# A change to a kernel

A Trainium2 kernel in raw Bass. Each change is traced through the code before it is run; then its result is given, and at the end why.

## The inputs

From the reference program:

~~~python
kernel_name = 'mk_adaln_ffn_d2_seqx_r4_6e709a'
~~~

The reference program's inputs, by name, type and shape:

~~~text
x: float32 [4, 512, 512]
fside_BxSxS_0: float32 [4, 512, 512]
cond_512: float32 [4, 128]
L0_cond_w: float32 [512]
L0_cond_u: float32 [512]
L0_ffn_router_w: float32 [512, 8]
L0_ffn_gate_w: float32 [8, 512, 512]
L0_ffn_up_w: float32 [8, 512, 512]
L0_ffn_down_w: float32 [8, 512, 512]
L0_ffn_shared_gate_w: float32 [512, 512]
L0_ffn_shared_up_w: float32 [512, 512]
L0_ffn_shared_down_w: float32 [512, 512]
L1_cond_w: float32 [512]
L1_cond_u: float32 [512]
L1_ffn_w1: float32 [2048, 512]
L1_ffn_w2: float32 [512, 2048]
~~~

## The kernel

This version passes the check below. Parts that the changes do not touch are left out, as marked.

~~~python
from contextlib import ExitStack
import concourse.bass as bass
from concourse import mybir
F32 = mybir.dt.float32
BF16 = mybir.dt.bfloat16
I32 = mybir.dt.int32
U32 = mybir.dt.uint32
ALU = mybir.AluOpType
ACT = mybir.ActivationFunctionType
AX = mybir.AxisListType
P = 128
EXP30 = 10686474581524.463
MAGIC = 12582912.0
EPS = 1e-5
class Steps:
    def __init__(self, eng, sem):
        self.eng, self.sem, self.base, self.n = eng, sem, 0, 0
    def mark(self, ins):
        self.n += 1
        ins.then_inc(self.sem, 1)
    def settle(self):
        self.eng.wait_ge(self.sem, self.base + self.n)
# ... lines 23 to 28 left out
def build(nc, x, fside, cond, w0, u0, router_w, gate_w, up_w, down_w, sh_gate, sh_up, sh_down,
          w1c, u1c, w1, w2, out, slot_rows, slot_out):
    B, T, C = x.shape
    TD = cond.shape[1]
    E = router_w.shape[1]
    F = gate_w.shape[2]
    FF = w1.shape[0]
    KC = C // P
    KF = F // P
    KG = FF // P
    TQ = T // P
    NT = B * TQ
    NCH = B * KC
    NS = NT + E - 1
    STEPS_A = 26
    NU = 2 * NT
    WE = 3 * KC * F
    assert C == F == T == 512 and TQ == 4 and KC == 4
# ... lines 47 to 49 left out
    rows_v = slot_rows.rearrange("(s p) c -> s p c", p=P)
# ... lines 51 to 53 left out
    def ytok_tiles(z):
        b, c = (z - 6) // 4, (z - 6) % 4
        if b == B - 1:
            return range(4 * b, 4 * b + 4) if c == 0 else ()
        return [4 * b + q for q in ((), (0,), (1, 2), (3,))[c]]
    def w1_unit(u, v):
        return (u, u % 2, 16 * (u // 2 + 1), 0, v, 0)
    def w2_unit(i, c):
        if c < 0:
# ... lines 63 to 69 stand in the diff
    def unit_rows(unit):
        u, a, loads, j, r, c = unit
        return w2_v[bass.ds(r, 1), :, c * 512:(c + 1) * 512].rearrange("o p f -> (o p) f") if j else w1_v[r]
    with ExitStack() as ctx:
        def sb(name, shape, dt=F32):
            return ctx.enter_context(nc.sbuf_tensor(name, shape, dt))
        def sem(name):
            return ctx.enter_context(nc.semaphore(name))
        resid = sb("resid", [P, NT * C])
        ytok = sb("ytok", [P, NT * C])
        r1tok = ytok
# ... lines 81 to 89 left out
        fk = sb("fk", [P, 2, TQ, P])
        xk = sb("xk", [P, 2, TQ, P])
# ... lines 92 to 109 left out
        xe = work[:, 0:2, :]
        xeT = work[:, 7:9, :].rearrange("p a (k t) -> p a k t", k=KC)
# ... lines 112 to 114 left out
        ident = sb("ident", [P, P])
# ... lines 116 to 121 left out
        sign_e = sb("sign_e", [P, E])
        par = sb("par", [P, 4, KC])
        cnd = den[:, 0, :].rearrange("p (b t) -> p b t", b=B)
        tf = sb("tf", [P, B])
        dhalf = sb("dhalf", [P, B])
        osh = sb("osh", [P, B])
        ew = sb("ew", [P, 2, KC])
        dec = sb("dec", [P, 2, KC, B])
        rw = sb("rw", [P, KC, E])
        lgT = work[0:E, 7, :]
        lg = sb("lg", [P, NT, E])
        score = sb("score", [P, NT])
        rt = num[:, :, :].rearrange("p a (k t) -> p (a k) t", t=NT * E)
# ... lines 135 to 143 left out
        wq = sb("wq", [P, 2, 8])
        sc = sb("sc", [P, 2, 16])
        rsc = sb("rsc", [P, NT])
        bank = [ctx.enter_context(nc.psum_tensor(f"bank{i}", [P, 512], F32)) for i in range(8)]
# ... lines 148 to 153 stand in the diff
        s_ws = [sem("s_ws0"), sem("s_ws1")]
        s_wsh = sem("s_wsh")
        s_resid = sem("s_resid")
        s_zero = sem("s_zero")
# ... lines 158 to 169 left out
        s_lgmm = sem("s_lgmm")
        s_lgT = sem("s_lgT")
        s_lgtr = sem("s_lgtr")
        s_lg = sem("s_lg")
        s_ytr = sem("s_ytr")
        s_ytok = sem("s_ytok")
# ... lines 176 to 189 left out
        s_scat = sem("s_scat")
# ... lines 191 to 196 left out
        s_xe = [sem("s_xe0"), sem("s_xe1")]
        s_xetr = sem("s_xetr")
        s_xeT = sem("s_xeT")
        s_eg = sem("s_eg")
        s_eu = sem("s_eu")
# ... lines 202 to 215 left out
        s_t1 = sem("s_t1")
# ... lines 217 to 222 left out
        s_y1 = sem("s_y1")
# ... lines 224 to 235 left out
        N_CONST = 13
# ... lines 237 to 239 left out
        t1 = late(8, 2).rearrange("p (a c) -> p a c", a=2)
# ... lines 241 to 244 left out
        q2T = late(15, 2).bitcast(BF16).rearrange("p (g t) -> p g t", g=KG)
        fin = late(17, 2).rearrange("p (a c) -> p a c", a=2)
        HPS = bank[0:4]
# ... lines 248 to 253 stand in the diff
        def unit_bank(unit):
            u, a = unit[0:2]
            free = isinstance(u, int) and not NU // 4 <= u < 3 * NU // 4
            return (KPS if free and a == 0 else MPS)[:, 0:256].bitcast(BF16)
        def route_1(dve, st, v_):
            def one(ins):
                st.mark(ins)
                st.settle()
            t_e = [P, NT, E]
            f = lambda k: rt[:, k, :].rearrange("p (t e) -> p t e", e=E)
            dve.wait_ge(s_lg, B)
            v_.tensor_reduce(score[:], lg[:, :, :], AX.X, ALU.max).then_inc(s_score, 1)
            dve.wait_ge(s_score, 1)
            st.mark(v_.tensor_tensor(out=f(0), in0=lg[:, :, :], in1=score[:].unsqueeze(2).to_broadcast(t_e),
                                     op=ALU.is_equal))
            st.settle()
            one(v_.tensor_tensor(out=f(1), in0=f(0), in1=iota_e[:].unsqueeze(1).to_broadcast(t_e),
                                 op=ALU.mult))
            one(v_.tensor_reduce(rs[:, 0, 0:NT], f(1), AX.X, ALU.min))
            v_.tensor_tensor(out=f(5), in0=iota_e[:].unsqueeze(1).to_broadcast(t_e),
                             in1=rs[:, 0, 0:NT].unsqueeze(2).to_broadcast(t_e),
                             op=ALU.is_equal).then_inc(s_oh, 1)
        def route_2(dve, st, v_):
            def one(ins):
                st.mark(ins)
                st.settle()
            e_t = [P, E, NT]
# ... lines 281 to 290 left out
            one(v_.tensor_reduce(r(1), g(3), AX.X, ALU.add))
            one(v_.tensor_tensor_scan(r(2), ones[:, 0:E], r(1), 0.0, ALU.mult, ALU.add))
            one(v_.tensor_tensor(out=r(3), in0=r(2), in1=r(1), op=ALU.subtract))
            one(v_.scalar_tensor_tensor(out=r(4), in0=r(3), scalar=float(P), in1=g(2)[:, :, 0],
                                        op0=ALU.mult, op1=ALU.subtract))
            one(v_.tensor_tensor(out=g(4), in0=g(2), in1=r(4).unsqueeze(2).to_broadcast(e_t), op=ALU.add))
            one(v_.tensor_tensor(out=f(1), in0=rt[:, 4, :].rearrange("p (e t) -> p t e", e=E),
                                 in1=MPS[:, 128:256].rearrange("p (t e) -> p t e", e=E), op=ALU.add))
            one(v_.tensor_tensor(out=f(3), in0=f(1), in1=f(5), op=ALU.mult))
            one(v_.tensor_reduce(r(5, NT), f(3), AX.X, ALU.add))
            v_.tensor_copy(pos[:], r(5, NT)).then_inc(s_pos, 1)
            ends = rs[0:1, 2, 0:E - 1].unsqueeze(1).to_broadcast([1, 24, E - 1])
            one(v_.tensor_tensor(out=cmp3[:, 0, :, 0:E - 1],
                                 in0=iota_s[0:1, :].unsqueeze(2).to_broadcast([1, 24, E - 1]),
                                 in1=ends, op=ALU.is_ge))
            one(v_.tensor_tensor(out=cmp3[:, 1, :, 0:E - 1], in0=cmp3[:, 0, :, 0:E - 1],
                                 in1=sign_e[0:1, 0:E - 1].unsqueeze(1).to_broadcast([1, 24, E - 1]),
                                 op=ALU.mult))
            one(v_.tensor_reduce(tabf[:, 0:2, 0:24], cmp3[:, :, :, 0:E - 1], AX.X, ALU.add))
            st.mark(v_.tensor_scalar(tabi[:, 0, 0:24], tabf[:, 0, 0:24], 48.0, 48.0, ALU.mult, ALU.add))
            st.mark(v_.tensor_scalar(tabi[:, 1, 0:24], tabf[:, 1, 0:24], float(WE), None, ALU.mult))
            st.mark(v_.tensor_scalar(tabi[:, 2, 0:E], rs[0:1, 2, 0:E], 1.0, None, ALU.add))
            st.settle()
            dve.sem_inc(s_tab, 1)
        block = ctx.enter_context(nc.Block())
        @block.sync
# ... lines 317 to 327 stand in the diff
                    b, c = m // KC, m % KC
                    if m >= 2:
                        sp.wait_ge(s_ktr, m - 1)
                        sp.wait_ge(s_xtr, m - 1)
                    sp.dma_start(fk[:, m % 2], f_v[b, :, :, c * P:(c + 1) * P]).then_inc(s_f[m % 2], 16)
                    sp.dma_start(xk[:, m % 2], x_v[b, :, :, c * P:(c + 1) * P]).then_inc(s_x[m % 2], 16)
                for j, src in enumerate((w1_v[n], w2_v[n // 4, :, (n % 4) * 512:(n % 4 + 1) * 512])):
                    if n >= 1:
                        sp.wait_ge(s_stat, 2 * (n - 1) + j + 1)
                    sp.dma_start(wstat_in[:, j], src).then_inc(s_ws[j], 16)
                if n == 0:
                    for j, src in enumerate((sh_gate, sh_up, sh_down)):
                        sp.dma_start(wsh[:, j], src.rearrange("(k p) f -> p k f", p=P)).then_inc(s_wsh, 16)
                if n == 2:
                    for b in range(B):
                        sp.dma_start(resid[:, b * TQ * C:(b + 1) * TQ * C].rearrange("p (q c) -> p q c", q=TQ),
                                     x_v[b]).then_inc(s_resid, 16)
                if n == 3:
                    sp.wait_ge(s_const, N_CONST)
                if n >= 3 and n < 3 + 12:
                    for s in range(2 * (n - 3), 2 * (n - 3) + 2):
                        sp.dma_start(rows_v[s], zero).then_inc(s_zero, 16)
            for e in range(E):
                dst = wexp[:, (e % 2) * WE:(e % 2 + 1) * WE].rearrange("p (m k f) -> p m k f", m=3, k=KC)
                if e == 1:
                    for m in (NCH, NCH + 1):
                        sp.wait_ge(s_ktr, m - 1)
                        sp.dma_start(fk[:, m % 2], f_v[0, :, :, m % KC * P:(m % KC + 1) * P]
                                     ).then_inc(s_f[m % 2], 16)
                    sp.wait_ge(s_y, NCH)
                    for u in range(8):
                        if u >= 2:
                            sp.wait_ge(s_tern, u - 1)
                        sp.dma_start(wraw[:, u % 2], w1_v[u]).then_inc(s_wr[u % 2], 16)
                    sp.wait_ge(s_down, NT)
                if e == 2:
                    sp.wait_ge(s_tab, 1)
                if e >= 2:
                    tiles = sp.value_load(tabi[0:1, 2, e - 2:e - 1], min_val=1, max_val=NS + 1)
                    sp.wait_ge(s_eo, tiles)
                for j, src in enumerate((gate_w, up_w, down_w)):
                    sp.dma_start(dst[:, j], src[e].rearrange("(k p) f -> p k f", p=P)).then_inc(s_wl, 16)
                sp.wait_ge(s_wl, 48 * (e + 1))
            with sp.Fori(0, NT // 2) as i:
                for a in range(2):
                    sp.wait_ge(s_fin, i * 2 + (a + 2))
                    sp.dma_start(out_v[bass.ds(i * 2 + a, 1)].rearrange("o p c -> (o p) c"),
                                 fin[:, a]).then_inc(s_store[a], 16)
            for a in range(2):
                sp.wait_ge(s_store[a], 16 * (NT // 2 + 1))
        @block.gpsimd
        def _(pool):
            st = Steps(pool, s_gstep)
            g = nc.gpsimd
            g.memset(ident[:], 0.0).then_inc(s_const, 1)
            g.memset(ones[:], 1.0).then_inc(s_const, 1)
            g.memset(bwd_n[:, T:T + 1], 0.0).then_inc(s_const, 1)
            g.memset(bwd_d[:, T:T + 1], 0.0).then_inc(s_const, 1)
            g.memset(zero, 0.0).then_inc(s_const, 1)
            pool.wait_ge(s_const, 5)
            g.affine_select(out=ident[:], in_=ident[:], compare_op=ALU.not_equal, fill=1.0, base=0,
                            pattern=[[-1, P]], channel_multiplier=1).then_inc(s_const, 1)
            g.affine_select(out=upper, in_=ones[:], compare_op=ALU.is_gt, fill=0.0, base=0,
                            pattern=[[1, P]], channel_multiplier=-1).then_inc(s_const, 1)
            g.iota(iota_e[:], pattern=[[1, E]], base=-E, channel_multiplier=0,
                   allow_small_or_imprecise_dtypes=True).then_inc(s_const, 1)
            g.iota(iota_j[:], pattern=[[P, NT]], base=0, channel_multiplier=0,
                   allow_small_or_imprecise_dtypes=True).then_inc(s_const, 1)
            g.iota(iota_s[:], pattern=[[1, 24]], base=0, channel_multiplier=0,
                   allow_small_or_imprecise_dtypes=True).then_inc(s_const, 1)
            g.iota(sign_e[:], pattern=[[0, E // 2], [-2, 2]], base=1, channel_multiplier=0,
                   allow_small_or_imprecise_dtypes=True).then_inc(s_const, 1)
            g.memset(magic[:], MAGIC).then_inc(s_const, 1)
            pool.wait_ge(s_const, 6)
            g.tensor_copy(identb[:], ident[:]).then_inc(s_const, 1)
            def products(n, p):
                pool.wait_ge(s_kexp, n + 1)
                g.tensor_tensor(out=ekv[:, p], in0=kk[:, p, 0], in1=ksb[:, p], op=ALU.mult).then_inc(s_pre, 1)
                pool.wait_ge(s_pre, n + 1)
                st.mark(g.tensor_tensor(out=ksb[:, p], in0=kk[:, p, 1], in1=ksb[:, p], op=ALU.mult))
            def sums(n, p):
                pool.wait_ge(s_comb, n + 1)
                st.settle()
                st.mark(g.tensor_tensor(out=den[:, p], in0=den[:, p], in1=kk[:, p, 1], op=ALU.add))
                st.settle()
                g.tensor_tensor(out=num[:, p], in0=num[:, p], in1=ksb[:, p], op=ALU.add).then_inc(s_nd, 1)
            for z in range(STEPS_A):
                if 1 <= z <= NCH:
# ... lines 416 to 425 stand in the diff
                                             ytok[:, t * C:(t + 1) * C], None).then_inc(s_scat, 16)
                if z >= 10:
                    m = z - 10
                    pool.wait_ge(s_dn, m + 1)
                    pool.wait_ge(s_resid, 16 * B)
                    g.tensor_tensor(out=resid[:, m * C:(m + 1) * C], in0=resid[:, m * C:(m + 1) * C],
                                    in1=dn_sb, op=ALU.add).then_inc(s_res, 1)
# ... lines 433 to 445 left out
            for t in range(NT + 4):
                if t < NT:
                    g.indirect_dma_start(resid[:, t * C:(t + 1) * C], None, slot_out[:, :],
                                         bass.IndirectOffsetOnAxis(ap=pos[:, t:t + 1], axis=0),
                                         compute_op=ALU.add).then_inc(s_mo[t % 4], 16)
# ... lines 451 to 460 stand in the diff
        @block.scalar
# ... lines 462 to 474 stand in the diff
                    act.wait_ge(s_nd, n - 1)
                a_(ksb[:, p], KPS[:, :], ACT.Copy).then_inc(s_kcopy, 1)
            def k_exp(n, p):
                act.wait_ge(s_ukc, n + 1)
                a_(kk[:, p], kk[:, p], ACT.Exp).then_inc(s_kexp, 1)
            def r_out(n, b, c):
                act.wait_ge(s_rtr, n - (NCH - 1))
                act.wait_ge(s_scat, 16 * NT)
                a_(r1tok[:, bass.ds(b * (TQ * C), TQ * C)].rearrange("p (q c) -> p q c", q=TQ)
                   [:, :, c * P:(c + 1) * P], YPS[:, :].rearrange("p (q c) -> p q c", q=TQ),
                   ACT.Copy).then_inc(s_rev, 1)
            def x_tanh(n):
# ... lines 487 to 489 left out
                a_(tx[:, n % 2], XPS[:, :], ACT.Tanh, scale=0.5).then_inc(s_tx, 1)
            def unit_round(unit):
                u, a, loads, j = unit[0:4]
                act.wait_ge(s_rms, 1)
                act.wait_ge(s_wr[a], loads)
                a_(wraw[:, a], wraw[:, a], ACT.Identity, scale=wq[:, j, 4:5], bias=magic[:, 0:1]
                   ).then_inc(s_wrnd, 1)
            def unit_load(unit):
# ... lines 498 to 528 stand in the diff
                        act.wait_ge(s_ws[j], 16 * (n + 1))
                        if n or j:
                            act.wait_ge(s_stat, 2 * n + j)
                        a_(junk, wstat_in[:, j], ACT.Square,
                           accum_out=wstat[:, j, n:n + 1]).then_inc(s_stat, 1)
                    x_tanh(n)
                if z == 18:
                    act.wait_ge(s_oh, 1)
# ... lines 537 to 558 stand in the diff
                a_(gtanh, GPS[:, :], ACT.Tanh, scale=0.5).then_inc(s_et, 1)
            def he_copy(s):
                act.wait_ge(s_ehtr, s + 2)
                act.wait_ge(s_eo, s + 1)
                a_(heT.rearrange("p k t -> p (k t)"), LPS[:, :], ACT.Copy).then_inc(s_ehT, 1)
            def o_copy(s, p, k):
                act.wait_ge(s_eo, s + 2)
                act.wait_ge(s_ost[p], k * 16 + 16)
                a_(oE[:, p], DPS[:, :], ACT.Copy).then_inc(s_oe, 1)
# ... lines 568 to 582 stand in the diff
                    n, b, c = chunk
                    if not isinstance(n, int) or n >= NCH + 2:
                        act.wait_ge(s_ktr, n - 1)
                        act.dma_start(fk[:, p], f_v[bass.ds(b, 1), :, :, c * P:(c + 1) * P
                                                    ].rearrange("o p q c -> (o p) q c")).then_inc(s_f[p], 16)
                for unit in units:
                    unit_load(unit)
                if fetch:
                    xe_load(s + 2, p)
# ... lines 592 to 595 left out
                if ratio:
                    r_out(*ratio)
                he_copy(s)
                if chunk:
                    k_copy(n, p)
                if fetch:
                    xe_copy(s + 2, p)
                for unit in units:
                    unit_round(unit)
# ... lines 605 to 620 left out
            def tanh_1(t, a):
                act.wait_ge(s_x1, t + 1)
                if not isinstance(t, int) or t >= 2:
                    act.wait_ge(s_y1, t - 1)
                a_(t1[:, a], resid[:, bass.ds(t * C, C)], ACT.Tanh, scale=0.5).then_inc(s_t1, 1)
            def q1T_copy(t, a):
                act.wait_ge(s_q1tr, t + 2)
                act.wait_ge(s_hh, t * 4 + 4)
                a_(q1T[:, a].rearrange("p k t -> p (k t)"), QPS[:, 0:512], ACT.Copy).then_inc(s_q1T, 1)
            def gelu(t, a, j):
                act.wait_ge(s_q2, t * 2 + 1)
                act.wait_ge(s_hh, t * 4 + (j + 9))
                a_(gel[:, a, j * 512:(j + 1) * 512], HPS[j][:, :], ACT.Gelu,
                   scale=sc[:, a, 4:5]).then_inc(s_gelu, 1)
            def scale_2(t, a):
                act.wait_ge(s_amax, t + 1)
                for h in range(2):
                    a_(gel[:, a, h * 1024:(h + 1) * 1024], gel[:, a, h * 1024:(h + 1) * 1024], ACT.Identity,
                       scale=sc[:, a, 6:7], bias=magic[:, 0:1]).then_inc(s_rnd, 1)
            def q2T_half(t):
                act.wait_ge(s_q2tr, t + 2)
                act.wait_ge(s_out, t + 1)
                a_(q2T[:, 0:8].rearrange("p g t -> p (g t)"), TPS[0], ACT.Copy).then_inc(s_q2Ta, 1)
# ... lines 644 to 668 left out
        def _(pe):
            pe.sem_inc(s_xetr, 2)
            pe.sem_inc(s_eu, 2)
# ... lines 672 to 674 left out
            pe.wait_ge(s_const, N_CONST)
            mm, tr = nc.tensor.matmul, nc.tensor.transpose
            def four(out, src, idt, done):
                for q in range(4):
                    last = tr(out[:, q * P:(q + 1) * P], src(q), idt)
                last.then_inc(done, 1)
            def k_tr(n, p, count):
                pe.wait_ge(s_f[p], count)
                if not isinstance(n, int) or n >= 1:
                    pe.wait_ge(s_kcopy, n)
                four(KPS, lambda q: fk[:, p, q, :], ident[:], s_ktr)
            def r_tr(n, p):
                pe.wait_ge(s_y, n + 1)
                if not isinstance(n, int):
# ... lines 689 to 691 left out
                four(YPS, lambda q: num[:, p, q * P:(q + 1) * P], ident[:], s_rtr)
            def w_tr(unit):
                u = unit[0]
                pe.wait_ge(s_tern, u + 1)
# ... lines 696 to 701 stand in the diff
                if shared:
# ... lines 703 to 709 stand in the diff
                            last = mm(LPS[0:E, :], rw[:, k, :], yb[:, k, :], start=k == 0, stop=k == KC - 1)
                        last.then_inc(s_lgmm, 1)
                    pe.wait_ge(s_wsh, 48)
                    if z > 6:
                        pe.wait_ge(s_gt, z - 6)
                    for k in range(KC):
                        last = mm(GPS[:, :], wsh[:, 0, k, c * P:(c + 1) * P], yb[:, k, :],
                                  start=k == 0, stop=k == KC - 1)
# ... lines 718 to 723 stand in the diff
                    if m:
                        pe.wait_ge(s_dn, m)
                    for j in range(KF):
                        last = mm(DPS[:, :], shT[:, m // 4 % 2, j, m % 4 * P:(m % 4 + 1) * P], wsh[:, 2, j, :],
                                  start=j == 0, stop=j == KF - 1)
                    last.then_inc(s_down, 1)
                if z < NCH:
# ... lines 731 to 733 left out
                    four(XPS, lambda q: xk[:, z % 2, q, :], ident[:], s_xtr)
                if shared:
                    if z > 6:
                        pe.wait_ge(s_h, z - 6)
                    for k in range(KC):
                        last = mm(UPS[:, :], wsh[:, 1, k, c * P:(c + 1) * P], yb[:, k, :],
                                  start=k == 0, stop=k == KC - 1)
                    last.then_inc(s_u, 1)
                    if c == 0:
                        pe.wait_ge(s_lgT, b + 1)
                        if b:
                            pe.wait_ge(s_lg, b)
                        for q in range(4):
# ... lines 747 to 755 stand in the diff
                    mm(MPS[:, 256:384], ones[:], rt[:, 5, :], start=True, stop=True).then_inc(s_cum, 1)
# ... lines 757 to 769 stand in the diff
                for k in range(KC):
                    last = mm(ps[:, :], xeT[:, p, k, :], wexp[:, bass.ds(at + (m_ * KC + k) * F, F)],
                              start=k == 0, stop=k == KC - 1)
                last.then_inc(done, 1)
            def e_gate(s, p):
                loads = pe.value_load(tabi[0:1, 0, bass.ds(s, 1)], min_val=48, max_val=48 * E)
                at = e_weights(s)
                pe.wait_ge(s_wl, loads)
                pe.wait_ge(s_xeT, s + 1)
                pe.wait_ge(s_gt, s + NT)
                e_product(0, GPS, s_eg, at, p)
            def e_up(s, p):
                at = e_weights(s)
                pe.wait_ge(s_eh, s + 1)
                e_product(1, UPS, s_eu, at, p)
            def e_h(s, p):
                pe.wait_ge(s_eh, s + 2)
                pe.wait_ge(s_ehT, s + 1)
                four(LPS, lambda q: hE[p][:, q * P:(q + 1) * P], ident[:], s_ehtr)
            def e_down(s):
                at = e_weights(s)
                pe.wait_ge(s_ehT, s + 2)
                pe.wait_ge(s_oe, s + 1)
                for j in range(KF):
                    last = mm(DPS[:, :], heT[:, j, :], wexp[:, bass.ds(at + (2 * KC + j) * F, F)],
# ... lines 795 to 804 stand in the diff
                    e_gate(s + 1, 1 - p)
                if ratio is not None:
                    r_tr(*ratio)
# ... lines 808 to 810 left out
                if fetch:
                    e_in(s + 2, p, k + 1)
                for unit in units:
                    w_tr(unit)
# ... lines 815 to 855 left out
            def step_1(t, a):
                at = lambda m: not isinstance(t, int) or 0 <= t + m < NT
# ... lines 858 to 875 left out
        def _(dve):
            st = Steps(dve, s_vstep)
            v_ = nc.vector
            for s_, k in ((s_q1tr, 1), (s_q1T, 1), (s_hh, 8), (s_gelu, 4), (s_q2, 4),
# ... lines 880 to 896 stand in the diff
                v_.tensor_scalar(kk[:, p, 1], ksb[:, p], par[:, 2 * l + 1, c:c + 1], 30.0,
                                 ALU.add, ALU.min).then_inc(s_ukc, 1)
            def scans(n, p, l, c, b):
                dve.wait_ge(s_pre, n + 1)
                if not isinstance(n, int) or n >= 1:
                    dve.wait_ge(s_comb, n)
                if not isinstance(n, int) or n >= 2:
                    dve.wait_ge(s_y, n - 1)
                if not isinstance(n, int) or n >= NCH + 2:
                    dve.wait_ge(s_rtr, n - (NCH + 1))
                d1 = dec[:, l, c, bass.ds(b, 1)]
                d = d1.to_broadcast([P, T])
                for sums_, bwd, src in ((den, bwd_d, kk[:, p, 0]), (num, bwd_n, ekv[:, p])):
                    st.mark(v_.tensor_tensor_scan(sums_[:, p], d, src, 0.0, ALU.mult, ALU.add))
                    st.mark(v_.tensor_tensor_scan(bwd[:, 0:T][:, ::-1], d, src[:, ::-1], 0.0,
                                                  ALU.mult, ALU.add))
                st.settle()
                st.mark(v_.scalar_tensor_tensor(out=den[:, p], in0=bwd_d[:, 1:T + 1], scalar=d1,
                                                in1=den[:, p], op0=ALU.mult, op1=ALU.add))
                st.settle()
                v_.scalar_tensor_tensor(out=num[:, p], in0=bwd_n[:, 1:T + 1], scalar=d1,
                                        in1=num[:, p], op0=ALU.mult, op1=ALU.add).then_inc(s_comb, 1)
            def ratio(n, p, l, b):
                dve.wait_ge(s_nd, n + 1)
                st.mark(v_.tensor_scalar(den[:, p], den[:, p], 1e-8, None, ALU.max))
                st.settle()
                st.mark(v_.reciprocal(den[:, p], den[:, p]))
                st.settle()
                o = osh[:, bass.ds(b, 1)]
                ins = v_.scalar_tensor_tensor(out=num[:, p], in0=num[:, p], scalar=o, in1=den[:, p],
                                              op0=ALU.mult, op1=ALU.mult)
                if l:
                    ins.then_inc(s_y, 1)
                    return
                st.mark(ins)
                st.settle()
                dve.wait_ge(s_tx, n + 1)
                if b >= 2:
                    dve.wait_ge(s_ytr, 4 * (b - 1))
                v_.scalar_tensor_tensor(out=y0T[:, b % 2, n % KC, :], in0=tx[:, p], scalar=1.0, in1=num[:, p],
                                        op0=ALU.add, op1=ALU.mult).then_inc(s_y, 1)
            def tern(unit):
                u, a = unit[0:2]
                dve.wait_ge(s_wrnd, u + 1)
                if not isinstance(u, int) or u >= 2:
                    dve.wait_ge(s_wtr, u - 1)
                v_.tensor_scalar(unit_tern(unit), wraw[:, a], MAGIC, 1.0, ALU.subtract, ALU.min
                                 ).then_inc(s_tern, 1)
            def w_out(unit):
                u, a, loads, j, r, c = unit
                dve.wait_ge(s_wtr, u + 1)
                dst = w2T[:, c * 4:(c + 1) * 4, bass.ds(r * P, P)] if j else w1T[:, :, r * P:(r + 1) * P]
                v_.tensor_scalar(dst, unit_bank(unit).rearrange("p (k t) -> p k t", k=4), -1.0, None, ALU.max
                                 ).then_inc(s_wT, 1)
            def gate_t(count, tanh_done, h_done, before):
                dve.wait_ge(tanh_done, count)
                if not isinstance(before, int) or before > 0:
# ... lines 954 to 968 stand in the diff
                    dve.wait_ge(s_u, z - 5)
                    if b >= 2:
                        dve.wait_ge(s_down, 4 * (b - 1))
                    v_.scalar_tensor_tensor(out=shT[:, b % 2, c, :], in0=gt1, scalar=0.5, in1=UPS[:, :],
                                            op0=ALU.mult, op1=ALU.mult).then_inc(s_h, 1)
                    if c == 0:
                        dve.wait_ge(s_lgtr, b + 1)
                        v_.tensor_copy(lg[:, 4 * b:4 * b + 4, :].rearrange("p t e -> p (t e)"),
                                       MPS[:, 0:4 * E]).then_inc(s_lg, 1)
# ... lines 978 to 980 left out
                if z == 18:
                    v_.tensor_reduce(wsum[:], wstat[:, :, :], AX.X, ALU.add).then_inc(s_wsum, 1)
                if z == 19:
                    dve.wait_ge(s_wtot, 1)
                    v_.tensor_scalar(wq[:, :, 0:1], MPS[:, 384:386].rearrange("p (j o) -> p j o", o=1),
                                     1.0 / (FF * C), EPS, ALU.mult, ALU.max).then_inc(s_sq, 1)
                if z == 21:
                    w = lambda k: wq[:, :, k:k + 1]
                    def one(ins):
                        st.mark(ins)
                        st.settle()
                    dve.wait_ge(s_sq, 2)
                    one(v_.reciprocal(w(2), w(1)))
                    one(v_.tensor_tensor(out=w(3), in0=w(2), in1=w(2), op=ALU.mult))
                    one(v_.tensor_tensor(out=w(3), in0=w(3), in1=w(0), op=ALU.mult))
                    one(v_.tensor_scalar(w(3), w(3), -0.5, 1.5, ALU.mult, ALU.add))
# ... lines 997 to 1006 stand in the diff
                if not isinstance(s, int) or s >= 1:
                    dve.wait_ge(s_ehtr, s)
                v_.scalar_tensor_tensor(out=hE[p], in0=gt1, scalar=0.5, in1=UPS[:, :],
                                        op0=ALU.mult, op1=ALU.mult).then_inc(s_eh, 1)
            dve.wait_ge(s_zero, 16 * (NS + 1))
# ... lines 1012 to 1017 stand in the diff
                if scan:
                    scans(*scan)
                if chunk:
                    guards(*chunk)
                for unit in before:
                    w_out(unit)
                for unit in units:
                    tern(unit)
                if not last:
                    e_hidden(s + 1, 1 - p)
                if done:
                    ratio(*done)
            for s in range(4):
                n = NCH + s
                e_step(s, s % 2, (n, s % 2, 1, s), (n - 1, (s - 1) % 2, 1, s - 1, 0) if s >= 1 else None,
                       (n - 2, s % 2, 1, 0) if s >= 2 else None,
                       units=[w2_unit(0, s)], before=[w2_unit(0, s - 1)] if s else ())
            with dve.Fori(1, 4) as i:
                st.enter(i, 4 * (2 + 5 + 1), 1)
                for c in range(KC):
                    n = i * KC + (NCH + c)
                    e_step(i * KC + c, c % 2, (n, c % 2, 1, c),
                           (i * KC + (NCH + c - 1), (c + 1) % 2, 1, (c + 3) % KC, i + (c + 3) // KC - 1),
                           (i * KC + (NCH + c - 2), c % 2, 1, i + (c + 2) // KC - 1),
                           units=[w2_unit(i, c)], before=[w2_unit(i, c - 1)])
# ... lines 1043 to 1051 left out
            def round_1(t, a):
                y = r1tok[:, bass.ds(t * C, C)]
                dve.wait_ge(s_y1, t + 1)
                small(v_.tensor_reduce(S(a, 0), y, AX.X, ALU.max, apply_absolute_value=True))
                small(v_.tensor_scalar(S(a, 0), S(a, 0), EPS, 1.0 / 127.0, ALU.max, ALU.mult))
                small(v_.reciprocal(S(a, 1), S(a, 0)))
                dve.wait_ge(s_gelu, t * 4)
                st.mark(v_.tensor_scalar(S(a, 4), S(a, 0), wq[:, 0, 5:6], None, ALU.mult))
                small(v_.tensor_scalar(y1, y, S(a, 1), MAGIC, ALU.mult, ALU.add))
                if not isinstance(t, int) or t >= 2:
                    dve.wait_ge(s_q1tr, t)
                v_.tensor_scalar(q1[:, a], y1, MAGIC, 127.0, ALU.subtract, ALU.min).then_inc(s_q1, 1)
# ... lines 1064 to 1079 left out
            def finish(t, a, k):
                dve.wait_ge(s_out, t + 2)
                dve.wait_ge(s_store[a], k * 16 + 16)
                v_.scalar_tensor_tensor(out=fin[:, a], in0=OPS[:, :], scalar=rsc[:, bass.ds(t, 1)],
                                        in1=resid[:, bass.ds(t * C, C)], op0=ALU.mult, op1=ALU.add
# ... lines 1085 to 1090 left out
            def step_1(t, a, k=None):
                at = lambda m: not isinstance(t, int) or 0 <= t + m < NT
                if at(1):
                    largest(t + 1, 1 - a)
                if at(3):
                    round_1(t + 3, 1 - a)
                if at(-1):
                    finish(t - 1, 1 - a, k)
                if at(0):
# ... lines 1100 to 1107 stand in the diff
                st.enter(i, 2 * (5 + 5))
                for a in range(2):
                    step_1(i * 2 + (a + 1), 1 - a, i)
                st.leave(5)
# ... lines 1112 to 1116 left out
def kernel(**inputs):
# ... lines 1118 to 1129 left out
    tokens, channels = inputs["x"].shape[0] * inputs["x"].shape[1], inputs["x"].shape[2]
    slots = tokens + 128 * inputs["L0_ffn_router_w"].shape[1]
    args.append(nc.dram_tensor("slot_rows", (slots, channels), f32, kind="Internal").ap())
    args.append(nc.dram_tensor("slot_out", (slots - 128, channels), f32, kind="Internal").ap())
# ... lines 1134 to 1136 left out
~~~

## The check

Each version is built for the chip and then run in the instruction-level simulator with its race detector on. The run must end, and the outputs must be finite and agree with the reference within bounds. A version can fail by a data race, a semaphore race, a deadlock, NaN or inf, wrong values, a read of memory that it has not written, or a refusal by the build. The simulator fills memory that was never written with NaN and refuses most reads of bytes that still belong to an earlier tile.

## Change 1, to the kernel above

~~~diff
--- before.py
+++ after.py
@@ -63,7 +63,7 @@
             i, c = i - 1, c + 4
         return (i * 4 + (NU // 4 + c), c % 2, i * 32 + 16 * (NU // 8 + c // 2 + 1), 1, i, c)
     def units_in_a(z):
-        return [w1_unit(u, u) for u in (2 * (z - 22), 2 * (z - 22) + 1)] if z >= 22 else []
+        return [w1_unit(u, u) for u in (2 * (z - 22), 2 * (z - 22) + 1)] if 22 <= z < 26 else []
     def units_late(s):
         k = 2 * (s - NT)
         return [w1_unit(3 * NU // 4 + k + h, NU // 4 + k + h) for h in range(2)] if s < NT + 4 else []
@@ -148,6 +148,7 @@
         KPS, XPS, GPS, UPS, DPS, YPS, LPS, MPS = bank
         s_const = sem("s_const")
         s_par = sem("s_par")
+        s_cnd = sem("s_cnd")
         s_tf = sem("s_tf")
         s_f = [sem("s_f0"), sem("s_f1")]
         s_x = [sem("s_xin0"), sem("s_xin1")]
@@ -248,6 +249,8 @@
         QPS = bank[4][:, :].bitcast(BF16)
         TPS = [bank[5][:, :].bitcast(BF16), bank[6][:, :].bitcast(BF16)]
         OPS = bank[7]
+        def ytok_bank(t):
+            return XPS if t > NT - TQ and t % 2 else YPS
         def unit_tern(unit):
             u, a = unit[0:2]
             return (wtern_a if isinstance(u, int) and u < NU // 4 else wtern_b)[:, a * 512:(a + 1) * 512]
@@ -317,11 +320,6 @@
         def _(sp):
             sp.dma_start(fk[:, 0], f_v[0, :, :, 0:P]).then_inc(s_f[0], 16)
             sp.dma_start(xk[:, 0], x_v[0, :, :, 0:P]).then_inc(s_x[0], 16)
-            with nc.allow_non_contiguous_dma(reason="vectors of 512 channels"):
-                for j, v in enumerate((w0, u0, w1c, u1c)):
-                    sp.dma_start(par[:, j, :], v.rearrange("(k p) -> p k", p=P)).then_inc(s_par, 16)
-                sp.dma_start(cnd, cond.unsqueeze(0).to_broadcast([P, B, TD])).then_inc(s_par, 16)
-                sp.dma_start(rw[:, :, :], router_w.rearrange("(k p) e -> p k e", p=P)).then_inc(s_par, 16)
             for n in range(NCH):
                 if n + 1 < NCH:
                     m = n + 1
@@ -416,10 +414,10 @@
                     sums(z - 1, (z - 1) % 2)
                 if z < NCH:
                     products(z, z % 2)
-                if z == 19:
+                if z in (19, 20):
                     pool.wait_ge(s_zero, 16 * (NS + 1))
                     pool.wait_ge(s_pos, 1)
-                    for t in range(NT):
+                    for t in range((z - 19) * NT // 2, (z - 18) * NT // 2):
                         pool.wait_ge(s_scaled, t + 1)
                         g.indirect_dma_start(slot_rows[:, :],
                                              bass.IndirectOffsetOnAxis(ap=pos[:, t:t + 1], axis=0),
@@ -451,10 +449,12 @@
                 if 3 <= t < NT + 3:
                     pool.wait_ge(s_mo[(t - 3) % 4], 16 * ((t - 3) // 4 + 1))
                     pool.sem_inc(s_x1, 1)
-                if t >= 4:
+                if t >= 4 + 2:
                     m = t - 4
                     r = r1tok[:, m * C:(m + 1) * C]
                     pool.wait_ge(s_t1, m + 1)
+                    if m == 2:
+                        pool.wait_ge(s_y1, 2)
                     st.mark(g.tensor_tensor(out=t1[:, m % 2], in0=t1[:, m % 2], in1=r, op=ALU.mult))
                     st.settle()
                     g.tensor_tensor(out=r, in0=r, in1=t1[:, m % 2], op=ALU.add).then_inc(s_y1, 1)
@@ -462,13 +462,6 @@
         def _(act):
             st = Steps(act, s_astep)
             a_ = nc.scalar.activation
-            act.wait_ge(s_par, 96)
-            act.wait_ge(s_tf, 1)
-            a_(tf[:], dhalf[:], ACT.Sigmoid).then_inc(s_tf, 1)
-            for l in range(2):
-                st.mark(a_(ew[:, l], par[:, 2 * l], ACT.Exp))
-            st.settle()
-            a_(ew[:, :, :], ew[:, :, :], ACT.Exp, scale=-1.0).then_inc(s_tf, 1)
             def k_copy(n, p):
                 act.wait_ge(s_ktr, n + 1)
                 if not isinstance(n, int) or n >= 2:
@@ -498,31 +491,61 @@
                 u, a = unit[0:2]
                 act.wait_ge(s_tern, u - 1)
                 act.dma_start(wraw[:, a], unit_rows(unit)).then_inc(s_wr[a], 16)
+            def xe_load(s, p):
+                act.wait_ge(s_xetr, s + 1)
+                act.dma_start(xe[:, p], rows_v[bass.ds(s, 1)].rearrange("o p c -> (o p) c")
+                              ).then_inc(s_xe[p], 16)
+            def xe_copy(s, p):
+                act.wait_ge(s_xetr, s + 3)
+                act.wait_ge(s_eu, s + 1)
+                a_(xeT[:, p].rearrange("p k t -> p (k t)"), XPS[:, :], ACT.Copy).then_inc(s_xeT, 1)
+            act.dma_start(cnd, cond.unsqueeze(0).to_broadcast([P, B, TD])).then_inc(s_cnd, 16)
+            with nc.allow_non_contiguous_dma(reason="vectors of 512 channels"):
+                for j, v in enumerate((w0, u0, w1c, u1c)):
+                    act.dma_start(par[:, j, :], v.rearrange("(k p) -> p k", p=P)).then_inc(s_par, 16)
+                act.dma_start(rw[:, :, :], router_w.rearrange("(k p) e -> p k e", p=P)).then_inc(s_par, 16)
+            k_copy(0, 0)
+            act.wait_ge(s_tf, 1)
+            a_(tf[:], dhalf[:], ACT.Tanh, scale=0.5).then_inc(s_tf, 1)
+            act.wait_ge(s_par, 80)
+            for l in range(2):
+                st.mark(a_(ew[:, l], par[:, 2 * l], ACT.Exp))
+            st.settle()
+            a_(ew[:, :, :], ew[:, :, :], ACT.Exp, scale=-1.0).then_inc(s_tf, 1)
             for z in range(STEPS_A):
                 if 6 <= z < 22:
                     k = z - 6
                     act.wait_ge(s_g, k + 1)
                     if k:
                         act.wait_ge(s_gt, k)
+                    if k % 4 == 0:
+                        act.wait_ge(s_lgmm, k // 4 + 1)
+                        if k:
+                            act.wait_ge(s_lgtr, k // 4)
+                        a_(lgT, LPS[0:E, :], ACT.Copy).then_inc(s_lgT, 1)
                     a_(gtanh, GPS[:, :], ACT.Tanh, scale=0.5).then_inc(s_tanh, 1)
-                if z < NCH:
+                if 1 <= z < NCH:
                     k_copy(z, z % 2)
+                for unit in units_in_a(z):
+                    unit_round(unit)
+                if z == STEPS_A - 2:
+                    act.wait_ge(s_scat, 16 * NT)
+                    for p in range(2):
+                        xe_load(p, p)
+                if z == STEPS_A - 1:
+                    for p in range(2):
+                        xe_copy(p, p)
                 if z >= 10:
                     m = z - 10
                     act.wait_ge(s_down, m + 1)
                     if m:
                         act.wait_ge(s_res, m)
                     a_(dn_sb, DPS[:, :], ACT.Copy).then_inc(s_dn, 1)
+                for q in ytok_tiles(z) if 6 <= z < 22 else ():
+                    act.wait_ge(s_ytr, q + 1)
+                    a_(ytok[:, q * C:(q + 1) * C], ytok_bank(q)[:, :], ACT.Copy).then_inc(s_ytok, 1)
                 if z < NCH:
                     k_exp(z, z % 2)
-                if 6 <= z < 22 and z % 4 == 2:
-                    act.wait_ge(s_lgmm, k // 4 + 1)
-                    if k:
-                        act.wait_ge(s_lgtr, k // 4)
-                    a_(lgT, LPS[0:E, :], ACT.Copy).then_inc(s_lgT, 1)
-                for q in ytok_tiles(z) if 6 <= z < 22 else ():
-                    act.wait_ge(s_ytr, q + 1)
-                    a_(ytok[:, q * C:(q + 1) * C], YPS[:, :], ACT.Copy).then_inc(s_ytok, 1)
                 if z < NCH:
                     n = z
                     for j in range(2):
@@ -537,22 +560,13 @@
                     a_(score[:], score[:], ACT.Sigmoid).then_inc(s_score, 1)
                     act.wait_ge(s_score, 2)
                     act.wait_ge(s_ytok, NT)
-                    for t in range(NT):
+                if z in (18, 19):
+                    for t in range((z - 18) * NT // 2, (z - 17) * NT // 2):
                         a_(ytok[:, t * C:(t + 1) * C], ytok[:, t * C:(t + 1) * C], ACT.Copy,
                            scale=score[:, t:t + 1]).then_inc(s_scaled, 1)
                 if z == 20:
                     act.wait_ge(s_sq, 1)
                     a_(wq[:, :, 1:2], wq[:, :, 0:1], ACT.Sqrt).then_inc(s_sq, 1)
-                for unit in units_in_a(z):
-                    unit_round(unit)
-            def xe_load(s, p):
-                act.wait_ge(s_xetr, s + 1)
-                act.dma_start(xe[:, p], rows_v[bass.ds(s, 1)].rearrange("o p c -> (o p) c")
-                              ).then_inc(s_xe[p], 16)
-            def xe_copy(s, p):
-                act.wait_ge(s_xetr, s + 3)
-                act.wait_ge(s_eu, s + 1)
-                a_(xeT[:, p].rearrange("p k t -> p (k t)"), XPS[:, :], ACT.Copy).then_inc(s_xeT, 1)
             def e_tanh(s):
                 act.wait_ge(s_eg, s + 1)
                 act.wait_ge(s_gt, s + NT)
@@ -568,15 +582,10 @@
                 act.wait_ge(s_oe, s + 2)
                 act.dma_start(moe_v[bass.ds(s, 1)].rearrange("o p c -> (o p) c"), oE[:, p]
                               ).then_inc(s_ost[p], 16)
-            act.wait_ge(s_scat, 16 * NT)
             act.sem_inc(s_oe, 1)
             act.sem_inc(s_ehT, 1)
             for p in range(2):
                 act.sem_inc(s_ost[p], 16)
-            for p in range(2):
-                xe_load(p, p)
-            for p in range(2):
-                xe_copy(p, p)
             e_tanh(0)
             def e_step(s, p, k, chunk=None, ratio=None, fetch=True, last=False, units=()):
                 if chunk:
@@ -696,6 +705,11 @@
                 if not isinstance(u, int) or u >= 2:
                     pe.wait_ge(s_wT, u - 1 if isinstance(u, int) and not NU // 4 <= u <= 3 * NU // 4 else u)
                 four(unit_bank(unit), lambda q: unit_tern(unit)[:, q * P:(q + 1) * P], identb[:], s_wtr)
+            def e_in(s, p, k):
+                pe.wait_ge(s_xe[p], k * 16 + 16)
+                if not isinstance(s, int) or s >= 1:
+                    pe.wait_ge(s_xeT, s)
+                four(XPS, lambda q: xe[:, p, q * P:(q + 1) * P], ident[:], s_xetr)
             for z in range(STEPS_A):
                 b, c = (z - 6) // 4, (z - 6) % 4
                 shared = 6 <= z < 22
@@ -703,7 +717,7 @@
                     yb = y0T[:, b % 2]
                     if c == 0:
                         pe.wait_ge(s_y, 4 * (b + 1))
-                        pe.wait_ge(s_par, 96)
+                        pe.wait_ge(s_par, 80)
                         if b:
                             pe.wait_ge(s_lgT, b)
                         for k in range(KC):
@@ -718,6 +732,11 @@
                     last.then_inc(s_g, 1)
                 if z < NCH:
                     k_tr(z, z % 2, 16 * (z // 2 + 1))
+                for unit in units_in_a(z - 1):
+                    w_tr(unit)
+                if z == STEPS_A - 1:
+                    e_in(0, 0, 0)
+                    e_in(1, 1, 0)
                 if z >= 10:
                     m = z - 10
                     pe.wait_ge(s_h, 4 * (m // 4 + 1))
@@ -747,9 +766,10 @@
                             last = tr(MPS[:, q * E:(q + 1) * E], lgT[:, q * P:(q + 1) * P], ident[0:E, 0:E])
                         last.then_inc(s_lgtr, 1)
                     for t in ytok_tiles(z):
-                        if t:
-                            pe.wait_ge(s_ytok, t)
-                        four(YPS, lambda k: yb[:, k, t % 4 * P:(t % 4 + 1) * P], ident[:], s_ytr)
+                        before = t - 1 if t > NT - TQ else t
+                        if before:
+                            pe.wait_ge(s_ytok, before)
+                        four(ytok_bank(t), lambda k: yb[:, k, t % 4 * P:(t % 4 + 1) * P], ident[:], s_ytr)
                 if z == 18:
                     pe.wait_ge(s_oh, 1)
                     mm(MPS[:, 128:256], upper, rt[:, 5, :], start=True, stop=True)
@@ -757,13 +777,6 @@
                 if z == 19:
                     pe.wait_ge(s_wsum, 1)
                     mm(MPS[:, 384:386], ones[:], wsum[:], start=True, stop=True).then_inc(s_wtot, 1)
-                for u in units_in_a(z):
-                    w_tr(u)
-            def e_in(s, p, k):
-                pe.wait_ge(s_xe[p], k * 16 + 16)
-                if not isinstance(s, int) or s >= 1:
-                    pe.wait_ge(s_xeT, s)
-                four(XPS, lambda q: xe[:, p, q * P:(q + 1) * P], ident[:], s_xetr)
             def e_weights(s):
                 return pe.value_load(tabi[0:1, 1, bass.ds(s, 1)], min_val=0, max_val=WE)
             def e_product(m_, ps, done, at, p):
@@ -795,10 +808,10 @@
                               start=j == 0, stop=j == KF - 1)
                 last.then_inc(s_eo, 1)
             pe.wait_ge(s_tab, 1)
-            e_in(0, 0, 0)
-            e_in(1, 1, 0)
             e_gate(0, 0)
             e_up(0, 0)
+            for unit in units_in_a(STEPS_A - 1):
+                w_tr(unit)
             pe.wait_ge(s_wT, 8)
             def e_step(s, p, k, chunk=None, ratio=None, fetch=True, last=False, units=()):
                 if not last:
@@ -880,17 +893,6 @@
                           (s_q2tr, 1), (s_q2Ta, 1), (s_q2Tv, 1), (s_out, 1), (s_fin, 1),
                           (s_store[0], 16), (s_store[1], 16)):
                 dve.sem_inc(s_, k)
-            dve.wait_ge(s_par, 96)
-            v_.tensor_reduce(dhalf[:], cnd, AX.X, ALU.add).then_inc(s_tf, 1)
-            dve.wait_ge(s_tf, 3)
-            st.mark(v_.tensor_scalar(dhalf[:], tf[:], 0.5, 0.5, ALU.mult, ALU.add))
-            st.mark(v_.tensor_scalar(osh[:], tf[:], 0.1, 0.4, ALU.mult, ALU.add))
-            st.settle()
-            for l in range(2):
-                for c in range(KC):
-                    st.mark(v_.tensor_scalar(dec[:, l, c, :], dhalf[:], ew[:, l, c:c + 1], None, ALU.mult))
-            st.settle()
-            dve.wait_ge(s_const, N_CONST)
             def guards(n, p, l, c):
                 dve.wait_ge(s_kcopy, n + 1)
                 st.mark(v_.tensor_scalar(kk[:, p, 0], ksb[:, p], 30.0, None, ALU.min))
@@ -954,15 +956,30 @@
                     dve.wait_ge(h_done, before)
                 v_.scalar_tensor_tensor(out=gt1, in0=gtanh, scalar=1.0, in1=GPS[:, :],
                                         op0=ALU.add, op1=ALU.mult).then_inc(s_gt, 1)
+            dve.wait_ge(s_cnd, 16)
+            v_.tensor_reduce(dhalf[:], cnd, AX.X, ALU.add).then_inc(s_tf, 1)
+            dve.wait_ge(s_par, 80)
+            guards(0, 0, 0, 0)
+            dve.wait_ge(s_tf, 3)
+            st.mark(v_.tensor_scalar(dhalf[:], tf[:], 0.25, 0.75, ALU.mult, ALU.add))
+            st.mark(v_.tensor_scalar(osh[:], tf[:], 0.05, 0.45, ALU.mult, ALU.add))
+            st.settle()
+            for l in range(2):
+                for c in range(KC):
+                    st.mark(v_.tensor_scalar(dec[:, l, c, :], dhalf[:], ew[:, l, c:c + 1], None, ALU.mult))
+            st.settle()
+            dve.wait_ge(s_const, N_CONST)
             for z in range(STEPS_A):
                 if 6 <= z < 22:
                     gate_t(z - 5, s_tanh, s_h, z - 6)
-                if 2 <= z < NCH + 2:
+                if 5 <= z < NCH + 2:
                     ratio(z - 2, z % 2, 0, (z - 2) // KC)
                 if 1 <= z <= NCH:
                     scans(z - 1, (z - 1) % 2, 0, (z - 1) % KC, (z - 1) // KC)
-                if z < NCH:
+                if 1 <= z < NCH:
                     guards(z, z % 2, 0, z % KC)
+                if 2 <= z < 5:
+                    ratio(z - 2, z % 2, 0, 0)
                 if 6 <= z < 22:
                     b, c = (z - 6) // 4, (z - 6) % 4
                     dve.wait_ge(s_gt, z - 5)
@@ -997,10 +1014,10 @@
                     one(v_.tensor_tensor(out=w(4), in0=w(3), in1=w(2), op=ALU.mult))
                     one(v_.reciprocal(w(5), w(4)))
                     v_.tensor_scalar(w(6), w(5), 1.0 / 127.0, None, ALU.mult).then_inc(s_rms, 1)
+                for unit in units_in_a(z - 1):
+                    w_out(unit)
                 for unit in units_in_a(z):
                     tern(unit)
-                for unit in units_in_a(z):
-                    w_out(unit)
             def e_hidden(s, p):
                 dve.wait_ge(s_gt, s + (NT + 1))
                 dve.wait_ge(s_eu, s + 3)
@@ -1012,6 +1029,8 @@
             dve.wait_ge(s_res, NT)
             gate_t(1, s_et, s_eh, 1)
             e_hidden(0, 0)
+            for unit in units_in_a(STEPS_A - 1):
+                w_out(unit)
             def e_step(s, p, chunk=None, scan=None, done=None, last=False, units=(), before=()):
                 if not last:
                     gate_t(s + 2, s_et, s_eh, s + 2)
@@ -1100,8 +1119,12 @@
                     q2T_half(t)
                 if at(1):
                     round_2(t + 1, 1 - a)
-            round_1(0, 0)
-            round_1(1, 1)
+            for t in range(2):
+                r = r1tok[:, t * C:(t + 1) * C]
+                dve.wait_ge(s_t1, t + 1)
+                v_.scalar_tensor_tensor(out=r, in0=t1[:, t], scalar=1.0, in1=r, op0=ALU.add, op1=ALU.mult
+                                        ).then_inc(s_y1, 1)
+                round_1(t, t)
             step_1(-1, 1)
             step_1(0, 0)
             with dve.Fori(0, 5) as i:
~~~

### Trace

1. Hunks in order.
 - `units_in_a` is bounded to 22 <= z < 26.
 - New `s_cnd`; new `ytok_bank` (XPS for tiles 13 and 15, else YPS).
 - SP loses six parameter loads. ACT gains them: cnd on `s_cnd`; four par and rw on `s_par`, waited at 80.
 - Pool scatter is split over z=19, 20. The y1 product starts at m=2, with a wait on `s_y1`.
 - ACT: prologue rewritten (Tanh for Sigmoid, `k_copy(0,0)` pulled out); lgT copy, `unit_round`, ytok copies, `xe_load` (z=24) and `xe_copy` (z=25) moved; scaling split over z=18, 19.
 - PE: `e_in` moved to z=25, `w_tr` delayed one trip, ytok waits changed.
 - DVE: prologue moved after `guards(0)`, early `ratio` after `guards`, `w_out` delayed, y1 of tiles 0 and 1 added.

2. Parameter counts. `s_par` receives 4*16 for par plus 16 for rw = 80, which is what ACT, DVE and PE wait for. cnd has 16 on `s_cnd`, waited by DVE before the reduce. Every wait is for the full total, so no partial DMA count is used. The cnd load leaves the `allow_non_contiguous_dma` block. Could the build object? Its last dimension is TD contiguous elements with a repeated source, so nothing in it is a strided element run.

3. Prologue values and cycle. sigmoid(x) = 0.5 + 0.5*tanh(x/2). Thus 0.5*sig+0.5 = 0.25t+0.75, and 0.1*sig+0.4 = 0.05t+0.45; both match. `s_tf`: DVE reduce gives 1, ACT Tanh 2, last Exp 3; DVE waits 3 before rewriting dhalf. ACT runs `k_copy(0, 0)` before its wait on `s_tf`; that needs `s_ktr` 1, from PE's k_tr(0), which needs `s_f` and the constants only. DVE's reduce does not need ACT compute. `guards(0)` needs `s_kcopy` 1 and par. No cycle. cnd lies in den[:,0]; the first scan over it is later on DVE, after `s_tf` 3.

4. Is `ratio` complete and still in time? z=2..4 gives n=0..2, and z=5..17 gives n=3..15: each once. `scans(n)` needs `s_y` n-1: at z=3, n=2 needs ratio(0), run at z=2; at z=4, n=3 needs ratio(1), run at z=3; at z=5, n=4 needs ratio(2), run at z=4. `guards(z)` overwrites kk, whose last readers include sums(z-2); `k_copy` waits `s_nd` n-1 and guards waits `s_kcopy`, so the order holds either way.

5. lgT copy before gtanh. At z=6, ACT waits `s_g` 1 then `s_lgmm` 1; PE issues the logits product before the gate. At z=10 it waits `s_lgtr` 1, posted by PE at z=6. Closed.

6. ytok copies now precede `k_exp(z)`. Can PE's transpose depend on that k_exp? At z=11, tile 4 follows the up product, which needs `s_h` 5 from DVE z=10. That trip needs guards(10), scans(9) and ratio(8), all fed by ACT trips up to 10. k_tr(11) needs `s_kcopy` 11, from ACT z=10. ACT's dn copy at z=11 precedes the ytok copy and needs `s_down` 2; PE's down precedes its up. No loop.

7. Tiles 12 to 15 at z=18. Tile 12 (YPS) waits `s_ytok` 12. Tile 13 (XPS) waits 12: the prior XPS reader is x_tanh(15) at ACT z=15, before tile 11's copy at z=17, and the Trainium skill's PSUM page calls ScalarE a strict FIFO. Tile 14 (YPS) waits 13, so tile 12 is read. Tile 15 (XPS) waits 14, so tile 13 is read. ACT copies from the same `ytok_bank(q)`. Closed.

8. Scatter halves. ACT scales 0..7 at z=18 and 8..15 at z=19; Pool scatters 0..7 at z=19 and 8..15 at z=20. ACT's dn copy m=10 at z=20 needs `s_res` 10, from Pool z=19, whose scatter needs only `s_scaled` 8 and `s_pos`. Pool z=20 needs `s_scaled` 16, from ACT z=19. The score wait and `s_ytok` NT remain at z=18, ahead of all scaling.

9. Delayed ternary units. Units 0,1: round and tern at z=22, w_tr and w_out at z=23. tern(2) at z=23 waits `s_wtr` 1, from PE z=23, which waits `s_tern` 1 from z=22. w_tr(2) at z=24 waits `s_wT` 1; DVE's w_out(0) comes before tern(2) at z=23. w_tr(4) at z=25 waits `s_wT` 3, done at z=24. SP's load of unit 7 waits `s_tern` 6, which is tern(5) at z=24. After the loop w_tr(6) waits `s_wT` 5, from DVE z=25, and w_out(6) follows e_hidden(0), which needs e_up(0), issued before w_tr(6). PE's `s_wT` 8 follows and guards KPS before the next chunk. MPS is first used for a unit at z=23, after tern(1), later on DVE than its z=19 read. Closed.

10. Expert inputs. ACT z=24 waits `s_scat` 256, then loads xe 0 and 1; `s_xetr` starts at 2, so both waits pass. PE z=25: e_in(0) needs `s_xe[0]` 16; ACT z=25 xe_copy(0) needs `s_xetr` 3; e_in(1) needs `s_xeT` 1; xe_copy(1) needs `s_xetr` 4. PE's down m=15 then needs `s_dn` 15, from ACT z=24. ACT's copy for m=15 comes after both xe copies, and PE needs nothing from it there. XPS before e_in(0): `s_scat` implies scaling, hence `s_ytok` 16, so tile 15 has been read.

11. Does work[:,0:2] or [:,7:9] hold something still live at z=24, 25? lgT in row 7 was last read at z=18, ahead of e_in on PE. dn_sb cannot be there on the evidence of the old code: it issued xe_load without waiting `s_res` 16, so Pool's last reads would have clashed. The lines placing the other views of work are left out; this stays a residual risk.

12. Last phase. DVE does t=0 and 1: waits `s_t1` t+1, writes (t1+1)*r, which equals Pool's r + t1*r, posts `s_y1`, then round_1(t) waits t+1. Pool's first post, m=2, waits `s_y1` 2, so counts 1, 2, 3 have one source each. tanh_1(2) rewrites t1[:,0] after `s_y1` 1, posted by the DVE reader. Pool at t=6 needs `s_t1` 3, from tanh_1(2), which needs `s_x1` 3 from Pool t=5. No cycle. DVE reads r1tok tiles written by ACT r_out: `s_t1` comes from a later ACT instruction on the FIFO queue. Operands are fp32 SBUF over all partitions, legal on DVE. Marks inside the dynamic loops are unchanged.

13. Weighing. No fault was found in the printed lines. The riskiest new access is e_in into XPS at z=25 with xe loaded early; `act.wait_ge(s_scat, 16 * NT)` closes the bank, while the hidden layout of work leaves some doubt, which would show as a race. The forecast is a pass.

Verdict before the run: it passes the check (chance of passing: 80 in 100).

### Result

The version passed the check.

## Why change 1 passed

A near version failed with a semaphore race:

~~~text
SemaphoreRace: Pool (I-770) increments semaphore 184:s_y1 from 2 to 3 and is not ordered after DVE (I-6833)'s wait for it >= 2, which can be met by DVE (I-6831) (incremented it to 2) and also by this update: on hardware the wait may pass after either.
~~~

From that version to this one:

~~~diff
--- before.py
+++ after.py
@@ -454,4 +454,6 @@
                     r = r1tok[:, m * C:(m + 1) * C]
                     pool.wait_ge(s_t1, m + 1)
+                    if m == 2:
+                        pool.wait_ge(s_y1, 2)
                     st.mark(g.tensor_tensor(out=t1[:, m % 2], in0=t1[:, m % 2], in1=r, op=ALU.mult))
                     st.settle()
~~~

The sharpest risk is `s_y1`, which now has two writers. DVE posts counts 1 and 2 from its `for t in range(2)` loop; Pool posts from 3 on, starting at m = 2.

Without the extra wait, the only wait that ties Pool's m = 2 product to DVE's posts is `pool.wait_ge(s_t1, m + 1)`, that is 3. `tanh_1(2)` supplies that after `s_y1` reaches 1, so nothing orders Pool's post after DVE's second one. `round_1(0)` stands between the two DVE posts and delays the second. Pool could then supply count 2, and `round_1(1)`'s wait for 2 could pass before tile 1's product finished. `tanh_1(3)` also waits for 2 before it overwrites `t1[:, 1]`.

The near version's message reports this: Pool (I-770) increments `s_y1` from 2 to 3, unordered with the DVE wait (I-6833), which DVE's I-6831 or Pool's update could meet.

The only added lines, `if m == 2:` and `pool.wait_ge(s_y1, 2)`, put Pool's first post after both DVE posts. The deciding rule is that a wait must not be reachable by an alternative increment that is ordered neither after the wait nor after the increments that the wait counted. The Trainium skill's VectorE page adds that the drain does not make a same-engine read-after-write safe, so the wait carries data. Corruption on a chip was not run.

The trace in hindsight. The forecast was right. Step 12 decided it: "Pool's first post, m=2, waits `s_y1` 2, so counts 1, 2, 3 have one source each", which is what the near run tests. It did not name the other reader of count 2, `tanh_1(3)`, and step 13 ranked the early expert load above this wait. One clause is false: step 8 says that Pool's z=19 scatter "needs only `s_scaled` 8 and `s_pos`", but it also waits for `s_zero`; SP posts that from its zero fills, so no cycle follows. Step 11 rested on left-out lines for the views of `work`, and step 2 assumed a contiguous `cond`; the pass leaves no race or build refusal from either in the simulator.

To carry over. When the first increments of a counting semaphore move to another engine, check that the engine that posts later waits for the last moved count or is ordered after the waits for the moved counts, since an earlier count reached through a third engine does not order it.
